# A change to a kernel

A Trainium2 kernel in Tile for eight cores. Each change is traced through the code before it is run; then its result is given, and at the end why.

## The inputs

From the reference program:

~~~python
kernel_name = 'mk_flamingo_gated_d2_seqx_r4_c39691'
~~~

The reference program's inputs, by name, type and shape, before any split over the cores:

~~~text
x: bfloat16 [2, 512, 1024]
ctx_4096: bfloat16 [2, 1024, 1024]
g_xattn: bfloat16 [2]
g_ffn: bfloat16 [2]
L0_xattn_x1_scale: bfloat16 [1]
L0_xattn_x1_zp: bfloat16 [1]
L0_xattn_x2_scale: bfloat16 [1]
L0_xattn_x2_zp: bfloat16 [1]
L0_ffn_W_org: bfloat16 [1024, 1024]
L0_ffn_lora_down: bfloat16 [8, 1024, 64]
L0_ffn_lora_up: bfloat16 [8, 64, 1024]
L0_ffn_lora_keys: bfloat16 [8, 128]
L0_ffn_Wq: bfloat16 [128, 1024]
L1_xattn_Wq: bfloat16 [1024, 1024]
L1_xattn_Wk: bfloat16 [1024, 256]
L1_xattn_Wv: bfloat16 [1024, 256]
L1_xattn_Wo: bfloat16 [1024, 1024]
L1_ffn_gate_w: bfloat16 [1025, 3]
L1_ffn_gate_b: bfloat16 [3]
L1_ffn_w1: bfloat16 [3, 1024, 1024]
L1_ffn_b1: bfloat16 [3, 1024]
L1_ffn_w2: bfloat16 [3, 1024, 1024]
L1_ffn_b2: bfloat16 [3, 1024]
~~~

## The kernel

This version passes the check below. Parts that the changes do not touch are left out, as marked.

~~~python
import contextlib
import math
import numpy as np
import concourse.bass as bass
import concourse.tile as tile
from concourse import mybir
from concourse.libnrt import PhysicalAddress
from concourse.kernels.custom_comms import subchip_allgather
from concourse.kernels.custom_comms.operand import DstId, remote_transfer
F32 = mybir.dt.float32
BF = mybir.dt.bfloat16
U8 = mybir.dt.uint8
# ... lines 13 to 17 left out
GROUPS = [list(range(8))]
N_ARMS = subchip_allgather.NODE * (1 if subchip_allgather.plan(4, 0) == subchip_allgather.plan(4, 1) else 4)
D = 1024
KT = 8
HD = 32
# ... lines 23 to 34 left out
def kernel(tc, ins, outs):
    nc = tc.nc
    out = outs[0]
    S, V, A, P, T = nc.sync, nc.vector, nc.scalar, nc.gpsimd, nc.tensor
    ident_np = np.eye(128, dtype=np.float32)
    tab = np.zeros((8, 128, 18), np.float32)
    for r in range(8):
        row = (r % 4) * 128 + np.arange(128)
        for R in range(8):
            tab[r, :, R] = float(R // 4 == r // 4)
            tab[r, :, 8 + R] = float(R == 4 * (r // 4))
        tab[r, :, 16] = (row < VL) / (VL * 1024.0)
# ... lines 47 to 52 stand in the diff
        xp = es.enter_context(tc.tile_pool(name="xp", bufs=2))
        sp = es.enter_context(tc.tile_pool(name="sp", bufs=2))
        ap_ = es.enter_context(tc.tile_pool(name="attn", bufs=3))
# ... lines 56 to 63 stand in the diff
            if gate:
                if len(flight) >= IN_FLIGHT:
                    tc.add_manual_dep(
                        d.ins, flight[-IN_FLIGHT].ins.name,
                        mybir.DependencyInfo(mybir.DependencyClass.Sync, mybir.DependencyReason.DATA),
                        reason="bounded loads in flight")
                flight.append(d)
            return d
        def load_w(name, ap, interleaved):
            t = wp.tile([128, KT, D], BF, name=name, tag="w")
            if interleaved:
                v = ap.rearrange("(n p k) c -> p n k c", n=2, k=4)
                for n in range(2):
                    for k in range(0, 4, 2):
                        ld(t[:, 4 * n + k:4 * n + k + 2, :], v[:, n, k:k + 2])
            else:
                v = ap.rearrange("(k p) c -> p k c", p=128)
                for k in range(0, KT, 2):
                    ld(t[:, k:k + 2, :], v[:, k:k + 2])
            return t
        early = wp.tile([128, 8 * D], BF, name="early", tag="w")
        craw = wp.tile([128, KT, D], BF, name="craw", tag="w")
        q2 = wp.tile([128, KT, D], BF, name="q2", tag="w")
        early2 = wp.tile([128, 8 * D], BF, name="early2", tag="w")
        wkv = early[:, 0:4096].rearrange("p (a k n) -> p a k n", a=2, k=KT)
        cT = early[:, 4096:6144].rearrange("p (k n) -> p k n", k=KT)
        lwq = early[:, 6144:7168]
        wTf = early[:, 7168:8192]
        wT = wTf.rearrange("p (k n) -> p k n", k=KT)
        q2u = early2[:, 0:4096].bitcast(U8).rearrange("p (k n) -> p k n", k=KT)
        wo_raw = early2[:, 4096:5120]
        kvo = early2[:, 5120:6144]
        q1b = early2[:, 6144:7168]
# ... lines 97 to 132 stand in the diff
        ld(gw_bf[:].rearrange("p (n k) c -> p n (k c)", n=2),
           ins["L1_ffn_gate_w"][0:D, :].rearrange("(n p k) c -> p n (k c)", n=2, k=4), gate=False)
        gwl = cp.tile([128, 6], BF, name="gwl")
        ld(gwl[:, 0:3], ins["L1_ffn_gate_w"][D:D + 1, :].to_broadcast([128, 3]), gate=False)
        ld(gwl[:, 3:6], ins["L1_ffn_gate_b"][None, :].to_broadcast([128, 3]), gate=False)
        b1r = cp.tile([24, 128], BF, name="b1r")
# ... lines 139 to 182 stand in the diff
            hT = xp.tile([128, KT, 128], BF, name="hT")
            pt = p1.tile([128, KT, 128], BF, name="pt", tag="b1")
            for n in range(2):
                for k in range(4):
                    T.transpose(pt[:, 4 * n + k, :], h[:, n * 512 + k:(n + 1) * 512:4], ident[:])
            if scale is None:
                V.tensor_copy(hT[:, 0:4, :], pt[:, 0:4, :])
                A.copy(hT[:, 4:8, :], pt[:, 4:8, :])
            else:
# ... lines 192 to 202 stand in the diff
        V.tensor_scalar(q1u[:], x_bf[:], qa[:, 0:1], qa[:, 1:2], ALU.mult, ALU.add)
        V.tensor_scalar(q1b[:], q1u[:], sc[:, 5:6], None, ALU.subtract)
        q1T = xp.tile([128, KT, 128], BF, name="hT")
# ... lines 206 to 260 stand in the diff
                T.matmul(ps_kv[:, g * 256:(g + 1) * 256], lhsT=wkv[:, 0, k, g * 128:(g + 1) * 128],
                         rhs=cT[:, k, :], start=k == 0, stop=k == KT - 1)
        for t in range(2):
# ... lines 264 to 270 stand in the diff
            for arm in tc.SwitchCoreId([mybir.EngineType.Pool], n=N_ARMS):
                me = subchip_allgather.plan(4, arm.node_id_4 & 1)[arm.pa.phys]
                cc.remote_dma_fused([
                    remote_transfer(
                        dst_ids=[DstId(rid=PhysicalAddress.from_phys(w.dst).rid, pnc=PhysicalAddress.from_phys(w.dst).pnc)],
                        dma_engine_mask=w.engines, remote_sem=cc.sems[0].sem, src=kvo, dst=kvs[:, me.rank, :])
# ... lines 277 to 315 stand in the diff
                for k in range(4):
                    for e in range(2):
                        T.matmul(pd[64 * e:64 * e + 64, j, :], lhsT=ldn[:, n, 2 * j + e, k, :], rhs=h1T[:, 4 * n + k, :],
                                 start=n + k == 0, stop=n + k == 4)
        pc = p1.tile([128, 64], F32, name="pc", tag="b1")
        T.matmul(pc[:], lhsT=ones_f[0:1, :], rhs=plall[0:1].rearrange("p r f -> p (r f)"), start=True, stop=True)
        lg = sp.tile([128, 8, 8], F32, name="lg")
        V.tensor_tensor(lg[:], pc[:].rearrange("p (r e) -> p e r", e=8), same_b[:, None, :].to_broadcast([128, 8, 8]), ALU.mult)
        ls = sp.tile([128, 8], F32, name="ls")
        V.reduce_sum(ls[:], lg[:], axis=AX.X)
        nmx = sp.tile([128, 1], F32, name="nmx")
        V.tensor_reduce(nmx[:], ls[:], AX.X, ALU.max, negate=True)
        ce = sp.tile([128, 8], F32, name="ce")
        cs = sp.tile([128, 1], F32, name="cs")
        A.activation(ce[:], ls[:], AF.Exp, bias=nmx[:], accum_out=cs[:])
        cr = sp.tile([128, 1], F32, name="cr")
        V.reciprocal(cr[:], cs[:])
        cf = sp.tile([128, 4], F32, name="cf")
        for hh in range(2):
            q = slice(64 * hh, 64 * hh + 64)
# ... lines 336 to 380 stand in the diff
                    ps = p2.tile([128, D], F32, name="psM", tag="b2")
                    for n in range(2):
                        T.matmul(ps[:, n * 512:(n + 1) * 512], lhsT=Q2[u][64 * i:64 * i + 64, j, :],
                                 rhs=K2[u][64 * i:64 * i + 64, n * 512:(n + 1) * 512], start=True, stop=True)
                    V.tensor_reduce(nms[u][:, j, i:i + 1], ps[:], AX.X, ALU.max, negate=True)
            else:
                pool, tag = (p2, "b2") if u == 0 and j % 2 else (pm, "m2")
                ps = pool.tile([128, 2, 512], F32, name="psM", tag=tag)
                for i in range(2):
                    T.matmul(ps[:, i, :], lhsT=Q2[u][64 * i:64 * i + 64, j, :],
                             rhs=K2[u][64 * i:64 * i + 64].rearrange("p (r c) -> p r c", r=4)[:, :, 0:128],
                             start=True, stop=True)
                V.tensor_reduce(nms[u][:, j, :], ps[:], AX.X, ALU.max, negate=True)
        def put_max(u, shift):
            V.tensor_scalar(m4z[u][:, :, 32:128:64], nms[u][:], shift, None, ALU.add)
            pt = p1.tile([128, 4, 128], F32, name="ptm", tag="b1")
            for j in range(4):
                T.matmul(pt[:, j, :], lhsT=m4z[u][:, j, :], rhs=ident[:], start=True, stop=True)
            V.tensor_tensor(Qm[u][:], pt[:], Q2[u][:], ALU.add)
        def attention(full, shift, ps_o):
            OT = xp.tile([128, KT, 128], BF, name="hT")
# ... lines 402 to 445 stand in the diff
        V.tensor_reduce(okr[:, 0:1], sums[:].rearrange("p u x -> p (u x)"), AX.X, ALU.min)
        V.tensor_reduce(okr[:, 1:2], sums[:].rearrange("p u x -> p (u x)"), AX.X, ALU.max)
        okf = sp.tile([128, 2], BF, name="okf")
        V.tensor_scalar(okf[:, 0:1], okr[:, 0:1], SUM_LO, None, ALU.is_ge)
        V.tensor_scalar(okf[:, 1:2], okr[:, 1:2], SUM_HI, None, ALU.is_le)
        pok = p1.tile([1, 2], F32, name="pok", tag="b1")
        T.matmul(pok[:], lhsT=ones_bf[:, 0:1], rhs=okf[:], start=True, stop=True)
        okt = sp.tile([1, 1], F32, name="okt")
        V.reduce_sum(okt[:], pok[:], axis=AX.X)
        oki = sp.tile([1, 1], I32, name="oki")
        V.tensor_copy(oki[:], okt[:])
# ... lines 457 to 498 stand in the diff
        gb = sp.tile([128, 5, 8], F32, name="gb")
        V.tensor_tensor(gb[:, 0:2], gv[:, 0:2], same_b[:, None, :].to_broadcast([128, 2, 8]), ALU.mult)
        V.tensor_tensor(gb[:, 2:5], gv[:, 2:5], first_b[:, None, :].to_broadcast([128, 3, 8]), ALU.mult)
        vts = sp.tile([128, 5], F32, name="vts")
        V.reduce_sum(vts[:], gb[:], axis=AX.X)
        rat = sp.tile([128, 1], F32, name="rat")
        V.tensor_scalar(rat[:], vts[:, 0:1], 1e-8, None, ALU.add)
        V.reciprocal(rat[:], rat[:])
        V.tensor_tensor(rat[:], rat[:], vts[:, 1:2], ALU.mult)
# ... lines 508 to 537 left out
        V.scalar_tensor_tensor(rk[:, 0:1], gt[:, 0:1], -1.0, gt[:, 1:2], ALU.mult, ALU.subtract)
        V.tensor_scalar(rk[:, 0:1], rk[:, 0:1], 2.0, None, ALU.add)
        V.scalar_tensor_tensor(rk[:, 1:2], gt[:, 0:1], 1.0, gt[:, 2:3], ALU.add, ALU.subtract)
        V.tensor_tensor(rk[:, 2:3], gt[:, 1:2], gt[:, 2:3], ALU.add)
        cgt = sp.tile([128, 2, 3], F32, name="cgt")
        V.tensor_scalar(cgt[:, 0, :], rk[:], 0.0, wv[:, 0:1], ALU.is_equal, ALU.mult)
        V.tensor_scalar(cgt[:, 1, :], rk[:], 1.0, wv[:, 1:2], ALU.is_equal, ALU.mult)
        cg = sp.tile([128, 3], F32, name="cg")
        V.tensor_tensor(cg[:], cgt[:, 0, :], cgt[:, 1, :], ALU.add)
# ... lines 547 to 560 stand in the diff
        for c in range(D // CH):
            s = slice(c * CH, (c + 1) * CH)
            pf = p2.tile([128, CH], F32, name="pf", tag="b2")
            T.matmul(pf[:], lhsT=identf[:], rhs=x3[:, s], start=True, stop=False)
            T.matmul(pf[:], lhsT=cTb[:], rhs=b2[:, s], start=False, stop=False)
            for e in range(3):
                for k in range(KT):
                    T.matmul(pf[:], lhsT=acts[e][:, k, :], rhs=w2[e][:, k, s], start=False, stop=e == 2 and k == KT - 1)
            V.tensor_copy(ofin[:, s], pf[:])
            with tc.collective(replica_groups=GROUPS, shared_outs=[oall[:, :, s]], sems=1, stream="o") as cc:
                inc = cc.remote_dma_broadcast_einops(oall[:, :, s], ofin[:, s], remote_sem=cc.sems[0], repeat="R p f -> S p R f")
                cc.wait_inc(cc.sems[0], inc, acquire=[oall[:, :, s]])
            S.dma_start(out=ov[:, :, s], in_=oall[:, :, s])
~~~

## The check

Each version is built for the chip and then run in the instruction-level simulator with its race detector on. The run must end, and the outputs must be finite and agree with the reference within bounds. A version can fail by a data race, a semaphore race, a deadlock, NaN or inf, wrong values, a read of memory that it has not written, or a refusal by the build. The simulator fills memory that was never written with NaN and refuses most reads of bytes that still belong to an earlier tile. Tile gives a tile its slot at its first write; tiles of one tag take their slots in the order in which the code first writes them, while other ready work may be reordered; a deadlock over slots is found when the kernel is built. The race detector takes semaphore waits and drains, with what follows from them, as order. Queue order serves between TensorE's matmuls and transposes, except in the row-tile case below; on another engine it does not order a compute instruction's write after an earlier compute instruction's read, whatever the distance. It also counts as data races, when nothing orders them, two engines on one PSUM bank and 32-partition quadrant, reads included; two matmuls from different row tiles of one tiling mode into one bank and quadrant; and two Pool instructions in which different Q7 cores both read or both write the same 16 partitions, the cores being counted from each operand's start partition. A wait on an engine's compute instruction covers its earlier compute instructions. Most reads of SBUF or PSUM bytes last written under another tensor's name are refused, padding included.

## Change 1, to the kernel above

~~~diff
--- before.py
+++ after.py
@@ -47,6 +47,7 @@
         tab[r, :, 17] = (row >= VL) / ((512 - VL) * 1024.0)
     ident_d = nc.inline_tensor(ident_np, name="ident_np")
     tab_d = nc.inline_tensor(tab.reshape(8 * 128, 18), name="tab_np")
+    ENG = mybir.EngineType
     with contextlib.ExitStack() as es:
         wp = es.enter_context(tc.tile_pool(name="wp", bufs=8))
         cp = es.enter_context(tc.tile_pool(name="cp", bufs=1))
@@ -56,8 +57,7 @@
         p2 = es.enter_context(tc.tile_pool(name="p2", bufs=2, space=PSUM))
         pm = es.enter_context(tc.tile_pool(name="pm", bufs=1, space=PSUM))
         p1 = es.enter_context(tc.tile_pool(name="p1", bufs=2, space=PSUM))
-        pidg = nc.gpsimd.partition_id()
-        pidt = nc.tensor.partition_id()
+        es.enter_context(tc.manual_schedule(engines={ENG.PE, ENG.DVE, ENG.Activation, ENG.Pool, ENG.SP}))
         flight = []
         def ld(dst, src, gate=True):
             d = S.dma_start(out=dst, in_=src)
@@ -97,36 +97,38 @@
         q1u = early2[:, 7168:7680].bitcast(U8)
         sc_bf = cp.tile([128, 8], BF, name="sc_bf")
         x_bf = cp.tile([128, D], BF, name="x_bf")
+        def ld_scale(eng, i, nm):
+            eng.dma_start(out=sc_bf[:, 4 + i:5 + i], in_=ins[nm][None, :].to_broadcast([128, 1]))
         ld(x_bf[:], ins["x"][0])
-        for i, nm in enumerate(("L0_xattn_x1_scale", "L0_xattn_x1_zp", "L0_xattn_x2_scale", "L0_xattn_x2_zp")):
-            (A, P)[i // 2].dma_start(out=sc_bf[:, 4 + i:5 + i], in_=ins[nm][None, :].to_broadcast([128, 1]))
+        ld_scale(A, 2, "L0_xattn_x2_scale")
+        ld_scale(A, 3, "L0_xattn_x2_zp")
+        ld_scale(A, 0, "L0_xattn_x1_scale")
+        ld_scale(S, 1, "L0_xattn_x1_zp")
+        ident = cp.tile([128, 128], BF, name="ident")
+        P.dma_start(out=ident[:], in_=ident_d[:, :])
         cv = ins["ctx_4096"][0].rearrange("(k p) n -> p k n", p=128)
         for k in range(KT):
             ld(craw[:, k, :], cv[:, k])
-        ident = cp.tile([128, 128], BF, name="ident")
-        P.dma_start(out=ident[:], in_=ident_d[:, :])
+            if k == 5:
+                for i, nm in enumerate(("g_xattn", "g_ffn")):
+                    ld(sc_bf[:, 2 * i:2 * i + 2], ins[nm][None, :].to_broadcast([128, 2]), gate=False)
         ld(wo_raw[:], ins["L0_ffn_W_org"][:, :])
         for a, nm in enumerate(("L1_xattn_Wk", "L1_xattn_Wv")):
             for k in range(0, KT, 4):
                 ld(wkv[:, a, k:k + 4], ins[nm].rearrange("(k p) n -> p k n", p=128)[:, k:k + 4])
-        for i, nm in enumerate(("g_xattn", "g_ffn")):
-            ld(sc_bf[:, 2 * i:2 * i + 2], ins[nm][None, :].to_broadcast([128, 2]), gate=False)
-        tabs = cp.tile([128, 18], F32, name="tabs")
-        P.dma_start(out=tabs[:], in_=tab_d[bass.ds(pidg * 128, 128), :])
-        same_b, first_b, vtm = tabs[:, 0:8], tabs[:, 8:16], tabs[:, 16:18]
         lkeys = cp.tile([8, 128], BF, name="lkeys")
         ld(lkeys[:], ins["L0_ffn_lora_keys"][:, :], gate=False)
         ld(lwq[:], ins["L0_ffn_Wq"][:, :])
         wTall = wp.tile([128, 8, KT * 128], BF, name="wTall", tag="w")
         lora = wp.tile([128, 2, KT, 512], BF, name="lora", tag="w")
-        ldv = ins["L0_ffn_lora_down"].rearrange("e (n p k) r -> p n e k r", n=2, k=4)
-        lupv = ins["L0_ffn_lora_up"].rearrange("e r n -> (e r) n").rearrange("(j p) n -> p j n", p=128)
-        lup = lora[:, 1].rearrange("p k n -> p (k n)").rearrange("p (j n) -> p j n", j=4)
+        ldv = ins["L0_ffn_lora_down"].rearrange("e (n p k) r -> p n e (k r)", n=2, k=4)
         ldn = lora[:, 0].rearrange("p k n -> p (k n)").rearrange("p (n e k r) -> p n e k r", n=2, e=8, k=4)
         for n in range(2):
             for e in range(0, 8, 4):
-                ld(ldn[:, n, e:e + 4].rearrange("p e k r -> p e (k r)"), ldv[:, n, e:e + 4].rearrange("p e k r -> p e (k r)"))
-        for j in range(0, 4, 1):
+                ld(ldn[:, n, e:e + 4].rearrange("p e k r -> p e (k r)"), ldv[:, n, e:e + 4])
+        lupv = ins["L0_ffn_lora_up"].rearrange("e r n -> (e r) n").rearrange("(j p) n -> p j n", p=128)
+        lup = lora[:, 1].rearrange("p k n -> p (k n)").rearrange("p (j n) -> p j n", j=4)
+        for j in range(4):
             ld(lup[:, j], lupv[:, j])
         wq = load_w("wq", ins["L1_xattn_Wq"], True)
         gw_bf = cp.tile([128, KT, 3], BF, name="gw_bf")
@@ -139,44 +141,65 @@
         ld(b1r[:], ins["L1_ffn_b1"].rearrange("e (k p) -> (e k) p", p=128), gate=False)
         b2 = cp.tile([3, D], BF, name="b2")
         ld(b2[:], ins["L1_ffn_b2"][:, :], gate=False)
+        wqp = wp.tile([128, KT, D], BF, name="wqp", tag="w")
+        wo = load_w("wo", ins["L1_xattn_Wo"], False)
+        w1 = [load_w(f"w1_{e}", ins["L1_ffn_w1"][e], True) for e in range(3)]
+        w2 = [load_w(f"w2_{e}", ins["L1_ffn_w2"][e], False) for e in range(3)]
+        K2 = [cp.tile([128, D], BF, name=f"K2_{u}") for u in range(4)]
+        V2 = cp.tile([128, KT, 8, HD + 1], BF, name="V2")
+        m4z = [cp.tile([128, 4, 128], BF, name=f"m4z{u}") for u in range(4)]
+        Q2 = [cp.tile([128, 4, 128], BF, name=f"Q2_{u}") for u in range(4)]
+        Qm = [cp.tile([128, 4, 128], BF, name=f"Qm_{u}") for u in range(4)]
+        ones_bf = cp.tile([128, 128], BF, name="ones_bf")
+        ones_f = cp.tile([128, 128], F32, name="ones_f")
         nhalf = cp.tile([128, 1], F32, name="nhalf")
+        pay = cp.tile([8, 2, 8], F32, name="pay")
+        junk = cp.tile([128, D], BF, name="junk")
+        V.memset(m4z[0][:], 0.0)
+        V.memset(ones_bf[:], 1.0)
         V.memset(nhalf[:], -0.5)
-        ones_bf = cp.tile([128, 128], BF, name="ones_bf")
-        V.memset(ones_bf[:], 1.0)
-        ones_f = cp.tile([128, 128], F32, name="ones_f")
+        V.memset(pay[:], 0.0)
         V.memset(ones_f[:], 1.0)
-        pay = cp.tile([8, 2, 8], F32, name="pay")
-        V.memset(pay[:], 0.0)
-        sc = cp.tile([128, 8], F32, name="sc")
-        V.tensor_copy(sc[:, 4:8], sc_bf[:, 4:8])
-        rs = cp.tile([128, 2], F32, name="rs")
-        V.reciprocal(rs[:, 0:2], sc[:, 4:8:2])
+        for u in range(1, 4):
+            V.memset(m4z[u][:], 0.0)
+        for u in range(2):
+            for i in range(2):
+                V.memset(Q2[u][64 * i + 32:64 * i + 64], 0.0)
+        A.activation(junk[:, 0:1], ones_f[:, 0:1], AF.Exp)
+        warm = pm.tile([128, 512], F32, name="warm", tag="m2")
+        for _ in range(14):
+            T.matmul(warm[:], lhsT=ones_bf[:], rhs=m4z[0][:].rearrange("p j q -> p (j q)"), start=True, stop=True)
         identf = cp.tile([128, 128], F32, name="identf")
-        def gemm(ps, hT, w, first=True, last=True):
-            for n in range(2):
-                for k in range(KT):
-                    T.matmul(ps[:, n * 512:(n + 1) * 512], lhsT=hT[:, k, :], rhs=w(k, n),
-                             start=first and k == 0, stop=last and k == KT - 1)
-        def stats(src):
-            st = sp.tile([128, 2, 6], F32, name="st")
-            for i in range(2):
-                V.bn_stats(st[:, i, :], src[:, i * 512:(i + 1) * 512])
+        tabs = cp.tile([128, 18], F32, name="tabs")
+        same_b, first_b, vtm = tabs[:, 0:8], tabs[:, 8:16], tabs[:, 16:18]
+        def bn(src, st, i):
+            V.bn_stats(st[:, i, :], src[:, i * 512:(i + 1) * 512])
+        def stats_end(st):
             mv = sp.tile([128, 2], F32, name="mv")
             V.bn_aggr(mv[:], st[:])
             ve = sp.tile([128, 1], F32, name="ve")
             V.tensor_scalar(ve[:], mv[:, 1:2], 1e-5, None, ALU.add)
             rstd = sp.tile([128, 1], F32, name="rstd")
             P.tensor_tensor(rstd[:], ve[:], nhalf[:], ALU.pow)
+            return mv, rstd
+        def neg_mean(mv, rstd):
             nmr = sp.tile([128, 1], F32, name="nmr")
             V.tensor_scalar(nmr[:], mv[:, 0:1], rstd[:], -1.0, ALU.mult, ALU.mult)
-            return mv, rstd, nmr
-        def layer_norm(ps, name):
+            return nmr
+        def normalise(src, mv, rstd, nmr):
+            h = xp.tile([128, D], BF, name="h")
+            V.tensor_scalar(h[:, 0:512], src[:, 0:512], mv[:, 0:1], rstd[:], ALU.subtract, ALU.mult)
+            A.activation(h[:, 512:D], src[:, 512:D], AF.Identity, scale=rstd[:], bias=nmr[:])
+            return h
+        def layer_norm(ps, mid=None):
             xt = xp.tile([128, D], F32, name="xres")
+            st = sp.tile([128, 2, 6], F32, name="st")
             A.copy(xt[:, 0:512], ps[:, 0:512])
-            mv, rstd, nmr = stats(ps)
-            h = xp.tile([128, D], BF, name="h")
-            V.tensor_scalar(h[:, 0:512], ps[:, 0:512], mv[:, 0:1], rstd[:], ALU.subtract, ALU.mult)
-            A.activation(h[:, 512:D], ps[:, 512:D], AF.Identity, scale=rstd[:], bias=nmr[:])
+            bn(ps, st, 0)
+            bn(ps, st, 1)
+            mv, rstd = stats_end(st)
+            nmr = neg_mean(mv, rstd)
+            h = normalise(ps, mv, rstd, nmr)
             A.copy(xt[:, 512:D], ps[:, 512:D])
             return xt, h, rstd, nmr
         def transpose_h(h, scale=None):
@@ -192,11 +215,30 @@
                 V.tensor_scalar(hT[:, 0:4, :], pt[:, 0:4, :], scale, None, ALU.mult)
                 A.activation(hT[:, 4:8, :], pt[:, 4:8, :], AF.Copy, scale=scale)
             return hT
-        def residual(ps, xt, stop=False):
+        def residual(ps, xt):
             for n in range(2):
                 s = slice(n * 512, (n + 1) * 512)
-                T.matmul(ps[:, s], lhsT=identf[:], rhs=xt[:, s], start=True, stop=stop)
-        _, rstd, nmr = stats(x_bf)
+                T.matmul(ps[:, s], lhsT=identf[:], rhs=xt[:, s], start=True, stop=False)
+        st = sp.tile([128, 2, 6], F32, name="st")
+        bn(x_bf, st, 0)
+        bn(x_bf, st, 1)
+        sc = cp.tile([128, 8], F32, name="sc")
+        rs = cp.tile([128, 2], F32, name="rs")
+        V.tensor_copy(sc[:, 6:8], sc_bf[:, 6:8])
+        V.reciprocal(rs[:, 1:2], sc[:, 6:7])
+        def quant(k, eng):
+            if eng is A:
+                A.activation(q2u[:, k, :], craw[:, k, :], AF.Identity, scale=rs[:, 1:2], bias=sc[:, 7:8])
+            else:
+                P.tensor_scalar(q2u[:, k, :], craw[:, k, :], rs[:, 1:2], sc[:, 7:8], ALU.mult, ALU.add)
+        def center(k):
+            V.tensor_scalar(q2[:, k, :], q2u[:, k, :], sc[:, 7:8], None, ALU.subtract)
+        mv, rstd = stats_end(st)
+        quant(0, A)
+        quant(1, P)
+        V.tensor_copy(sc[:, 4:6], sc_bf[:, 4:6])
+        V.reciprocal(rs[:, 0:1], sc[:, 4:5])
+        nmr = neg_mean(mv, rstd)
         qa = sp.tile([128, 2], F32, name="qa")
         V.tensor_scalar(qa[:, 0:1], rstd[:], rs[:, 0:1], None, ALU.mult)
         V.tensor_scalar(qa[:, 1:2], nmr[:], rs[:, 0:1], sc[:, 5:6], ALU.mult, ALU.add)
@@ -206,55 +248,69 @@
         pt = p1.tile([128, KT, 128], BF, name="pt", tag="b1")
         for k in range(KT):
             T.transpose(pt[:, k, :], q1b[:, k * 128:(k + 1) * 128], ident[:])
+        quant(2, A)
+        quant(3, P)
+        center(0)
         V.tensor_copy(q1T[:, 0:4, :], pt[:, 0:4, :])
         A.copy(q1T[:, 4:8, :], pt[:, 4:8, :])
-        for k in range(KT):
-            if k % 2 == 0:
-                A.activation(q2u[:, k, :], craw[:, k, :], AF.Identity, scale=rs[:, 1:2], bias=sc[:, 7:8])
-            else:
-                P.tensor_scalar(q2u[:, k, :], craw[:, k, :], rs[:, 1:2], sc[:, 7:8], ALU.mult, ALU.add)
-            V.tensor_scalar(q2[:, k, :], q2u[:, k, :], sc[:, 7:8], None, ALU.subtract)
+        center(1)
+        quant(4, A)
+        quant(5, P)
+        center(2)
+        center(3)
+        quant(6, A)
+        quant(7, P)
+        P.dma_start(out=identf[:], in_=ident_d[:, :])
+        pidg = nc.gpsimd.partition_id()
+        P.dma_start(out=tabs[:], in_=tab_d[bass.ds(pidg * 128, 128), :])
+        pidt = nc.tensor.partition_id()
+        kk = (pidt % 4) * 2
+        ps_a = p2.tile([128, D], F32, name="ps_a", tag="b2")
+        def g1(k):
+            for n in range(2):
+                T.matmul(ps_a[:, n * 512:(n + 1) * 512], lhsT=q1T[:, k, :], rhs=q2[:, k, n * 512:(n + 1) * 512],
+                         start=k == 0, stop=k == KT - 1)
+        for k in range(5):
+            g1(k)
+        center(4)
+        pt = p1.tile([128, KT, 128], BF, name="pt", tag="b1")
+        for n in range(2):
+            for k in range(4):
+                T.transpose(pt[:, 4 * n + k, :], wo_raw[:, n * 512 + k:(n + 1) * 512:4], ident[:])
+        A.copy(wT[:], pt[:])
+        center(5)
+        center(6)
+        center(7)
+        g1(5)
+        g1(6)
+        cts = []
+        for t in range(2):
+            pt = p1.tile([128, KT, 128], BF, name="pt", tag="b1")
+            for k in range(KT):
+                T.transpose(pt[:, k, :], craw[:, bass.ds(kk + t, 1), k * 128:(k + 1) * 128].rearrange("p a n -> p (a n)"), ident[:])
+            A.copy(cT[:, :, t * 128:(t + 1) * 128], pt[:])
+            if t == 0:
+                g1(7)
         V.tensor_copy(sc[:, 0:4], sc_bf[:, 0:4])
         tg = cp.tile([128, 4], F32, name="tg")
         A.activation(tg[:], sc[:, 0:4], AF.Tanh)
         c1 = cp.tile([128, 1], F32, name="c1")
         V.tensor_scalar(c1[:], tg[:, 0:1], sc[:, 4:5], sc[:, 6:7], ALU.mult, ALU.mult)
-        V.tensor_copy(identf[:], ident[:])
-        ps_a = p2.tile([128, D], F32, name="ps_a", tag="b2")
-        for k in range(KT):
-            for n in range(2):
-                T.matmul(ps_a[:, n * 512:(n + 1) * 512], lhsT=q1T[:, k, :], rhs=q2[:, k, n * 512:(n + 1) * 512],
-                         start=k == 0, stop=k == KT - 1)
         x1 = xp.tile([128, D], F32, name="xres")
+        st = sp.tile([128, 2, 6], F32, name="st")
         for n in range(2):
             s = slice(n * 512, (n + 1) * 512)
             V.scalar_tensor_tensor(x1[:, s], ps_a[:, s], c1[:], x_bf[:, s], ALU.mult, ALU.add)
-        K2 = [cp.tile([128, D], BF, name=f"K2_{u}") for u in range(4)]
-        V2 = cp.tile([128, KT, 8, HD + 1], BF, name="V2")
-        m4z = [cp.tile([128, 4, 128], BF, name=f"m4z{u}") for u in range(4)]
-        Q2 = [cp.tile([128, 4, 128], BF, name=f"Q2_{u}") for u in range(4)]
-        Qm = [cp.tile([128, 4, 128], BF, name=f"Qm_{u}") for u in range(4)]
-        for u in range(4):
-            for i in range(2):
-                P.memset(K2[u][64 * i + 32:64 * i + 64, :], 1.0)
-                P.memset(Q2[u][64 * i + 32:64 * i + 64], 0.0)
-            P.memset(m4z[u][:], 0.0)
-        P.memset(V2[:, :, :, HD:HD + 1], 1.0)
-        pt = p1.tile([128, KT, 128], BF, name="pt", tag="b1")
-        for n in range(2):
-            for k in range(4):
-                T.transpose(pt[:, 4 * n + k, :], wo_raw[:, n * 512 + k:(n + 1) * 512:4], ident[:])
-        A.copy(wT[:], pt[:])
+        bn(x1, st, 0)
+        bn(x1, st, 1)
         with tc.collective(replica_groups=GROUPS, shared_outs=[wTall[:]], sems=1, stream="w") as cc:
             inc = cc.remote_dma_broadcast_einops(wTall[:], wTf, remote_sem=cc.sems[0], repeat="R p f -> S p R f")
             cc.wait_inc(cc.sems[0], inc, acquire=[wTall[:]])
         wTv = wTall[:].rearrange("p r (k o) -> p r k o", k=KT)
-        kk = (pidt % 4) * 2
-        for t in range(2):
-            pt = p1.tile([128, KT, 128], BF, name="pt", tag="b1")
-            for k in range(KT):
-                T.transpose(pt[:, k, :], craw[:, bass.ds(kk + t, 1), k * 128:(k + 1) * 128].rearrange("p a n -> p (a n)"), ident[:])
-            A.copy(cT[:, :, t * 128:(t + 1) * 128], pt[:])
+        for u in range(3):
+            for i in range(2):
+                P.memset(K2[u][64 * i + 32:64 * i + 64, :], 1.0)
+        mv, rstd = stats_end(st)
         ps_kv = pm.tile([128, 1024], F32, name="ps_kv", tag="m2")
         for g in range(2):
             for k in range(KT):
@@ -264,7 +320,37 @@
             for k in range(KT):
                 T.matmul(ps_kv[:, 512 + t * 256:512 + (t + 1) * 256], lhsT=cT[:, k, t * 128:(t + 1) * 128],
                          rhs=wkv[:, 1, k, :], start=k == 0, stop=k == KT - 1)
+        nmr = neg_mean(mv, rstd)
+        h1 = normalise(x1, mv, rstd, nmr)
+        h1T = transpose_h(h1, tg[:, 2:3])
         A.copy(kvo[:], ps_kv[:])
+        pk = p1.tile([128, 8], BF, name="pk", tag="b1")
+        T.transpose(pk[:], lkeys[:], ident[0:8, 0:8])
+        kT = cp.tile([128, 8], BF, name="kT")
+        V.tensor_copy(kT[:], pk[:])
+        phs = p1.tile([128, KT], F32, name="phs", tag="b1")
+        for n in range(2):
+            for k in range(4):
+                T.matmul(phs[:, 4 * n + k:4 * n + k + 1], lhsT=h1[:, n * 512 + k:(n + 1) * 512:4], rhs=ones_bf[:, 0:1],
+                         start=True, stop=True)
+        hs = sp.tile([128, KT], F32, name="hs")
+        V.tensor_copy(hs[:], phs[:])
+        pg = p1.tile([128, KT, 8], F32, name="pg", tag="b1")
+        for n in range(2):
+            for k in range(4):
+                T.matmul(pg[:, 4 * n + k, :], lhsT=lwq[:, n * 512 + k:(n + 1) * 512:4], rhs=kT[:], start=True, stop=True)
+        Gm = cp.tile([128, KT, 8], F32, name="Gm")
+        V.tensor_scalar(Gm[:], pg[:], 1.0 / (512.0 * math.sqrt(128.0)), None, ALU.mult)
+        ps_b = p2.tile([128, D], F32, name="ps_b", tag="b2")
+        residual(ps_b, x1)
+        pl = p1.tile([1, 8], F32, name="pl", tag="b1")
+        for k in range(KT):
+            T.matmul(pl[:], lhsT=hs[:, k:k + 1], rhs=Gm[:, k, :], start=k == 0, stop=k == KT - 1)
+        V.tensor_copy(pay[0:1, 0, :], pl[:])
+        plall = cp.tile([8, 8, 8], F32, name="plall")
+        with tc.collective(replica_groups=GROUPS, shared_outs=[plall[:]], sems=1, stream="s") as cc:
+            inc = cc.remote_dma_broadcast_einops(plall[:], pay[:, 0, :], remote_sem=cc.sems[0], repeat="R p f -> S p R f")
+            cc.wait_inc(cc.sems[0], inc, acquire=[plall[:]])
         kvs = cp.tile([128, 4, 1024], BF, name="kvs")
         with tc.collective(replica_groups=GROUPS, shared_outs=[kvs[:]], sems=2, stream="kv") as cc:
             passed = cc.remote_sem_update_broadcast(cc.sems[1]).ins
@@ -277,39 +363,16 @@
                     for w in me.writes])
             cc.wait_inc(cc.sems[0], 16, acquire=[kvs[:]])
             cc.wait_inc(cc.sems[1], passed.remote_sem_inc(), acquire=[kvs[:]])
-        pk = p1.tile([128, 8], BF, name="pk", tag="b1")
-        T.transpose(pk[:], lkeys[:], ident[0:8, 0:8])
-        kT = cp.tile([128, 8], BF, name="kT")
-        V.tensor_copy(kT[:], pk[:])
-        pg = p1.tile([128, KT, 8], F32, name="pg", tag="b1")
+        for i in range(2):
+            P.memset(K2[3][64 * i + 32:64 * i + 64, :], 1.0)
+        P.memset(V2[:, :, :, HD:HD + 1], 1.0)
+        for u in range(2, 4):
+            for i in range(2):
+                P.memset(Q2[u][64 * i + 32:64 * i + 64], 0.0)
         for n in range(2):
-            for k in range(4):
-                T.matmul(pg[:, 4 * n + k, :], lhsT=lwq[:, n * 512 + k:(n + 1) * 512:4], rhs=kT[:], start=True, stop=True)
-        Gm = cp.tile([128, KT, 8], F32, name="Gm")
-        V.tensor_scalar(Gm[:], pg[:], 1.0 / (512.0 * math.sqrt(128.0)), None, ALU.mult)
-        mv, rstd, nmr = stats(x1)
-        h1 = xp.tile([128, D], BF, name="h")
-        V.tensor_scalar(h1[:, 0:512], x1[:, 0:512], mv[:, 0:1], rstd[:], ALU.subtract, ALU.mult)
-        A.activation(h1[:, 512:D], x1[:, 512:D], AF.Identity, scale=rstd[:], bias=nmr[:])
-        h1T = transpose_h(h1, tg[:, 2:3])
-        phs = p1.tile([128, KT], F32, name="phs", tag="b1")
-        for n in range(2):
-            for k in range(4):
-                T.matmul(phs[:, 4 * n + k:4 * n + k + 1], lhsT=h1[:, n * 512 + k:(n + 1) * 512:4], rhs=ones_bf[:, 0:1],
-                         start=True, stop=True)
-        hs = sp.tile([128, KT], F32, name="hs")
-        V.tensor_copy(hs[:], phs[:])
-        pl = p1.tile([1, 8], F32, name="pl", tag="b1")
-        for k in range(KT):
-            T.matmul(pl[:], lhsT=hs[:, k:k + 1], rhs=Gm[:, k, :], start=k == 0, stop=k == KT - 1)
-        V.tensor_copy(pay[0:1, 0, :], pl[:])
-        plall = cp.tile([8, 8, 8], F32, name="plall")
-        with tc.collective(replica_groups=GROUPS, shared_outs=[plall[:]], sems=1, stream="s") as cc:
-            inc = cc.remote_dma_broadcast_einops(plall[:], pay[:, 0, :], remote_sem=cc.sems[0], repeat="R p f -> S p R f")
-            cc.wait_inc(cc.sems[0], inc, acquire=[plall[:]])
-        ps_b = p2.tile([128, D], F32, name="ps_b", tag="b2")
-        residual(ps_b, x1)
-        gemm(ps_b, h1T, lambda k, n: wTv[:, 4 * n:4 * n + 4, k, :], first=False, last=False)
+            for k in range(KT):
+                T.matmul(ps_b[:, n * 512:(n + 1) * 512], lhsT=h1T[:, k, :], rhs=wTv[:, 4 * n:4 * n + 4, k, :],
+                         start=False, stop=False)
         pd = p1.tile([128, 4, 128], F32, name="pd", tag="b1")
         for j in range(4):
             for n in range(2):
@@ -336,45 +399,46 @@
             V.tensor_scalar(cf[q, :], ce[q, hh:8:2], cr[q, :], None, ALU.mult)
         hlT = cp.tile([128, 4, 128], BF, name="hlT")
         for j in range(4):
-            V.tensor_scalar(hlT[:, j, :], pd[:, j, :], cf[:, j:j + 1], None, ALU.mult)
+            if j % 2:
+                A.activation(hlT[:, j, :], pd[:, j, :], AF.Copy, scale=cf[:, j:j + 1])
+            else:
+                V.tensor_scalar(hlT[:, j, :], pd[:, j, :], cf[:, j:j + 1], None, ALU.mult)
         for n in range(2):
             for j in range(4):
                 T.matmul(ps_b[:, n * 512:(n + 1) * 512], lhsT=hlT[:, j, :], rhs=lup[:, j, n * 512:(n + 1) * 512],
                          start=False, stop=j == 3)
-        wqp = wp.tile([128, KT, D], BF, name="wqp", tag="w")
-        for k in range(KT):
-            for g in range(2):
-                (V if (k + g) % 2 else P).tensor_copy(
+        def put_k(u, cpy):
+            g, a = u // 2, u % 2
+            for i in range(2):
+                cpy(K2[u][64 * i:64 * i + HD, :].rearrange("p (r c) -> p r c", r=4),
+                    kvs[64 * i + 32 * a:64 * i + 32 * a + HD, :, g * 256:(g + 1) * 256])
+        def put_v(r4, cpy):
+            cpy(V2[:, 2 * r4:2 * r4 + 2].rearrange("p t v c -> p (t v) c")[:, :, 0:HD],
+                kvs[:, r4, 512:1024].rearrange("p (x d) -> p x d", d=HD))
+        x2, h2, _, _ = layer_norm(ps_b)
+        put_k(0, P.tensor_copy)
+        for r4 in range(4):
+            put_v(r4, P.tensor_copy)
+        for u in range(1, 4):
+            put_k(u, P.tensor_copy)
+        h2T = transpose_h(h2)
+        for g in range(2):
+            for k in range(KT):
+                V.tensor_copy(
                     wqp[:, k, g * 512:(g + 1) * 512].rearrange("p (j l d) -> p j l d", j=4, l=4),
                     wq[:, k, g * 512:(g + 1) * 512].rearrange("p (l j d) -> p j l d", j=4, l=4),
                 )
-        for g in range(2):
-            for a in range(2):
-                for i in range(2):
-                    P.tensor_copy(
-                        K2[2 * g + a][64 * i:64 * i + HD, :].rearrange("p (r c) -> p r c", r=4),
-                        kvs[64 * i + 32 * a:64 * i + 32 * a + HD, :, g * 256:(g + 1) * 256])
-        for r4 in range(4):
-            P.tensor_copy(
-                V2[:, 2 * r4:2 * r4 + 2].rearrange("p t v c -> p (t v) c")[:, :, 0:HD],
-                kvs[:, r4, 512:1024].rearrange("p (x d) -> p x d", d=HD))
-        wo = load_w("wo", ins["L1_xattn_Wo"], False)
-        w1 = [load_w(f"w1_{e}", ins["L1_ffn_w1"][e], True) for e in range(3)]
-        w2 = [load_w(f"w2_{e}", ins["L1_ffn_w2"][e], False) for e in range(3)]
-        x2, h2, _, _ = layer_norm(ps_b, "h2")
-        h2T = transpose_h(h2)
-        for g in range(2):
             pq = p1.tile([128, 4, 128], F32, name="pq", tag="b1")
-            for j in range(4):
-                for k in range(KT):
+            for k in range(KT):
+                for j in range(4):
                     T.matmul(pq[:, j, :], lhsT=wqp[:, k, g * 512 + j * 128:g * 512 + (j + 1) * 128], rhs=h2T[:, k, :],
-                             start=k == 0, stop=k == KT - 1)
+                             start=k + j == 0, stop=k + j == KT + 2)
             for i in range(2):
                 A.activation(Q2[2 * g][64 * i:64 * i + 32], pq[64 * i:64 * i + 32], AF.Copy, scale=HD ** -0.5)
-                V.tensor_scalar(Q2[2 * g + 1][64 * i:64 * i + 32], pq[64 * i + 32:64 * i + 64], HD ** -0.5, None, ALU.mult)
+            for i in range(2):
+                A.activation(Q2[2 * g + 1][64 * i:64 * i + 32], pq[64 * i + 32:64 * i + 64], AF.Copy, scale=HD ** -0.5)
         nms = [cp.tile([128, 4, 2], F32, name=f"nm{u}") for u in range(4)]
         sums = cp.tile([128, 4, 8], F32, name="sums")
-        x3s = []
         def row_max(u, j, full):
             if full:
                 for i in range(2):
@@ -402,44 +466,66 @@
             for j in range(4):
                 row_max(0, j, full)
             put_max(0, shift)
-            for u in range(4):
-                g, a = u // 2, u % 2
-                po = p1.tile([128, 8, HD + 1], F32, name="po", tag="b1")
-                pts = [None] * KT
-                def pv(kt):
-                    for i in range(2):
-                        for j in range(4):
-                            T.matmul(po[:, 4 * i + j, :], lhsT=pts[kt][:, i, j * 128:(j + 1) * 128],
-                                     rhs=V2[:, kt, 4 * g + a + 2 * i, :], start=kt + i + j == 0, stop=kt + i + j == KT + 3)
-                for kt in range(KT):
-                    ps = p2.tile([128, 2, 512], F32, name="psS", tag="b2")
-                    for i in range(2):
-                        T.matmul(ps[:, i, :], lhsT=K2[u][64 * i:64 * i + 64, kt * 128:(kt + 1) * 128],
-                                 rhs=Qm[u][64 * i:64 * i + 64].rearrange("p j q -> p (j q)"), start=True, stop=True)
-                    pts[kt] = ap_.tile([128, 2, 512], BF, name="PT")
-                    A.activation(pts[kt][:], ps[:], AF.Exp)
-                    if kt > 0:
-                        pv(kt - 1)
-                    if u < 3 and kt in (0, 1, 3, 5):
-                        row_max(u + 1, (0, 1, 3, 5).index(kt), full)
-                    if u < 3 and kt == 6:
-                        put_max(u + 1, shift)
-                    if u == 3 and kt == 2:
-                        if ps_o is None:
-                            ps_o = pm.tile([128, D], F32, name="ps_o", tag="m2")
-                        residual(ps_o, x2)
-                pv(KT - 1)
-                V.tensor_copy(sums[:, u, :], po[:, :, HD])
+            pts, po, Ous = {}, {}, {}
+            korder = (0, 1, 2, 3, 4, 6, 5, 7)
+            def wo_part(ks):
+                for n in range(2):
+                    for k in ks:
+                        T.matmul(ps_o[:, n * 512:(n + 1) * 512], lhsT=OT[:, k, :], rhs=wo[:, k, n * 512:(n + 1) * 512],
+                                 start=False, stop=k == 7)
+            def scores(u, kt):
+                ps = p2.tile([128, 2, 512], F32, name="psS", tag="b2")
+                for i in range(2):
+                    T.matmul(ps[:, i, :], lhsT=K2[u][64 * i:64 * i + 64, kt * 128:(kt + 1) * 128],
+                             rhs=Qm[u][64 * i:64 * i + 64].rearrange("p j q -> p (j q)"), start=True, stop=True)
+                pts[u, kt] = ap_.tile([128, 2, 512], BF, name="PT")
+                A.activation(pts[u, kt][:], ps[:], AF.Exp)
+            def pv(u, kt):
+                if kt == 0:
+                    po[u] = p1.tile([128, 8, HD + 1], F32, name="po", tag="b1")
+                for i in range(2):
+                    for j in range(4):
+                        T.matmul(po[u][:, 4 * i + j, :], lhsT=pts[u, kt][:, i, j * 128:(j + 1) * 128],
+                                 rhs=V2[:, kt, 4 * (u // 2) + u % 2 + 2 * i, :], start=kt + i + j == 0,
+                                 stop=kt + i + j == KT + 3)
+            def divide(u):
+                V.tensor_copy(sums[:, u, :], po[u][:, :, HD])
                 rc = sp.tile([128, 8], F32, name="rc")
                 V.reciprocal(rc[:], sums[:, u, :])
                 V.tensor_scalar(rc[:], rc[:], tg[:, 1:2], None, ALU.mult)
-                Ou = ap_.tile([128, 8, HD], BF, name="Ou")
-                V.tensor_tensor(Ou[:], po[:, :, 0:HD], rc[:, :, None].to_broadcast([128, 8, HD]), ALU.mult)
+                Ous[u] = ap_.tile([128, 8, HD], BF, name="Ou")
+                V.tensor_tensor(Ous[u][:], po[u][:, :, 0:HD], rc[:, :, None].to_broadcast([128, 8, HD]), ALU.mult)
+            def put_o(u):
                 pto = p1.tile([128, 2, 128], BF, name="pto", tag="b1")
                 for i in range(2):
-                    T.transpose(pto[:, i, :], Ou[:, 4 * i:4 * i + 4, :].rearrange("p j d -> p (j d)"), ident[:])
-                V.tensor_copy(OT[:, 4 * g + a:4 * g + a + 3:2, :], pto[:])
-            gemm(ps_o, OT, lambda k, n: wo[:, k, n * 512:(n + 1) * 512], first=False)
+                    T.transpose(pto[:, i, :], Ous[u][:, 4 * i:4 * i + 4, :].rearrange("p j d -> p (j d)"), ident[:])
+                k0 = 4 * (u // 2) + u % 2
+                V.tensor_copy(OT[:, k0:k0 + 3:2, :], pto[:])
+            seq = [(u, kt) for u in range(4) for kt in range(KT)]
+            for ix, (u, kt) in enumerate(seq):
+                scores(u, kt)
+                if kt == 1 and u > 0:
+                    put_o(u - 1)
+                if ix > 0:
+                    pv(*seq[ix - 1])
+                    if kt == 0:
+                        divide(u - 1)
+                if u < 3 and kt in (1, 2, 4, 5):
+                    row_max(u + 1, (1, 2, 4, 5).index(kt), full)
+                if u < 3 and kt == 7:
+                    put_max(u + 1, shift)
+                if u == 3 and kt == 2:
+                    if ps_o is None:
+                        ps_o = pm.tile([128, D], F32, name="ps_o", tag="m2")
+                    residual(ps_o, x2)
+                if u == 3 and kt == 4:
+                    wo_part(korder[0:3])
+                if u == 3 and kt == 6:
+                    wo_part(korder[3:6])
+            pv(3, KT - 1)
+            divide(3)
+            put_o(3)
+            wo_part(korder[6:8])
             return ps_o
         ps_o = attention(False, -SHIFT, None)
         okr = sp.tile([128, 2], F32, name="okr")
@@ -457,42 +543,42 @@
         n_ok = nc.values_load(oki[:], min_val=0, max_val=256)
         with tc.If(n_ok < 256):
             attention(True, 0.0, ps_o)
-        x3, h3, rstd, nmr = layer_norm(ps_o, "h3")
+        x3, h3, rstd, nmr = layer_norm(ps_o)
         h3T = transpose_h(h3)
+        rsum = sp.tile([128, 1], F32, name="rsum")
+        A.activation(junk[:], x3[:], AF.Abs, scale=rstd[:], bias=nmr[:], accum_out=rsum[:])
         pgl = p1.tile([128, 4], F32, name="pgl", tag="b1")
         for k in range(KT):
             T.matmul(pgl[:, 0:3], lhsT=h3T[:, k, :], rhs=gw_bf[:, k, :], start=k == 0, stop=k == KT - 1)
-        junk = cp.tile([128, D], BF, name="junk")
-        rsum = sp.tile([128, 1], F32, name="rsum")
-        A.activation(junk[:], x3[:], AF.Abs, scale=rstd[:], bias=nmr[:], accum_out=rsum[:])
         gwlf = cp.tile([128, 6], F32, name="gwlf")
         V.tensor_copy(gwlf[:], gwl[:])
         glg = sp.tile([128, 3], F32, name="glg")
         V.tensor_tensor(glg[:], pgl[:, 0:3], gwlf[:, 3:6], ALU.add)
         V.tensor_copy(pay[0:1, 1, 2:5], glg[0:1, :])
-        pst = p1.tile([1, 2], F32, name="pst", tag="b1")
-        T.matmul(pst[:], lhsT=rsum[:], rhs=vtm, start=True, stop=True)
-        V.tensor_copy(pay[0:1, 1, 0:2], pst[:])
-        gall = cp.tile([8, 8, 8], F32, name="gall")
-        with tc.collective(replica_groups=GROUPS, shared_outs=[gall[:]], sems=1, stream="s") as cc:
-            inc = cc.remote_dma_broadcast_einops(gall[:], pay[:, 1, :], remote_sem=cc.sems[0], repeat="R p f -> S p R f")
-            cc.wait_inc(cc.sems[0], inc, acquire=[gall[:]])
         b1f = cp.tile([128, 24], F32, name="b1f")
         pb = p1.tile([128, 24], BF, name="pb", tag="b1")
         T.transpose(pb[:], b1r[:], ident[0:24, 0:24])
         V.tensor_copy(b1f[:], pb[:])
-        acts = []
-        for e, fn in ((0, AF.Tanh), (1, AF.Gelu), (2, AF.Silu)):
-            aT = cp.tile([128, KT, 128], BF, name=f"aT{e}")
-            for fh in range(2):
-                pp = p1.tile([128, 4, 128], F32, name="pp", tag="b1")
-                for f4 in range(4):
-                    f = 4 * fh + f4
-                    for k in range(KT):
-                        T.matmul(pp[:, f4, :], lhsT=w1[e][:, k, f * 128:(f + 1) * 128], rhs=h3T[:, k, :],
-                                 start=k == 0, stop=k == KT - 1)
-                    A.activation(aT[:, f, :], pp[:, f4, :], fn, bias=b1f[:, 8 * e + f:8 * e + f + 1])
-            acts.append(aT)
+        gall = cp.tile([8, 8, 8], F32, name="gall")
+        acts = [cp.tile([128, KT, 128], BF, name=f"aT{e}") for e in range(3)]
+        fns = (AF.Tanh, AF.Gelu, AF.Silu)
+        def up(e, fh):
+            pp = p1.tile([128, 4, 128], F32, name="pp", tag="b1")
+            for f4 in range(4):
+                f = 4 * fh + f4
+                for k in range(KT):
+                    T.matmul(pp[:, f4, :], lhsT=w1[e][:, k, f * 128:(f + 1) * 128], rhs=h3T[:, k, :],
+                             start=k == 0, stop=k == KT - 1)
+                A.activation(acts[e][:, f, :], pp[:, f4, :], fns[e], bias=b1f[:, 8 * e + f:8 * e + f + 1])
+        up(0, 0)
+        pst = pm.tile([1, 2], F32, name="pst", tag="m2")
+        T.matmul(pst[:], lhsT=rsum[:], rhs=vtm, start=True, stop=True)
+        V.tensor_copy(pay[0:1, 1, 0:2], pst[:])
+        with tc.collective(replica_groups=GROUPS, shared_outs=[gall[:]], sems=1, stream="s") as cc:
+            inc = cc.remote_dma_broadcast_einops(gall[:], pay[:, 1, :], remote_sem=cc.sems[0], repeat="R p f -> S p R f")
+            cc.wait_inc(cc.sems[0], inc, acquire=[gall[:]])
+        up(0, 1)
+        up(1, 0)
         pgb = pm.tile([128, 512], F32, name="pgb", tag="m2")
         T.matmul(pgb[:, 0:64], lhsT=ones_f[0:1, :], rhs=gall[0:1].rearrange("p r f -> p (r f)"), start=True, stop=True)
         gv = pgb[:, 0:64].rearrange("p (r f) -> p f r", f=8)
@@ -547,14 +633,22 @@
         dg = cp.tile([128, 3, 128], F32, name="dg")
         for e in range(3):
             V.tensor_scalar(dg[:, e, :], identf[:], cg[:, e:e + 1], None, ALU.mult)
+        up(1, 1)
         crep = pm.tile([128, 3, 128], F32, name="crep", tag="m2")
         T.matmul(crep[:], lhsT=ones_f[:], rhs=dg[:], start=True, stop=True)
         pcT = p1.tile([3, 128], F32, name="pcT", tag="b1")
         T.transpose(pcT[:], cg[:], identf[:])
         cTb = cp.tile([3, 128], BF, name="cTb")
         V.tensor_copy(cTb[:], pcT[:])
-        for e in range(3):
-            V.tensor_tensor(acts[e][:], acts[e][:], crep[:, e, None, :].to_broadcast([128, KT, 128]), ALU.mult)
+        def scale_act(e):
+            for fh in range(2):
+                q = slice(4 * fh, 4 * fh + 4)
+                V.tensor_tensor(acts[e][:, q], acts[e][:, q], crep[:, e, None, :].to_broadcast([128, 4, 128]), ALU.mult)
+        scale_act(0)
+        scale_act(1)
+        up(2, 0)
+        up(2, 1)
+        scale_act(2)
         oall = wp.tile([128, 8, D], BF, name="oall", tag="w")
         ofin = cp.tile([128, D], BF, name="ofin")
         ov = out.rearrange("b (r p) n -> p (b r) n", p=128)
~~~

### Trace

1. The diff, hunk by hunk.
   - Hunks 1 and 2: `ENG` is added, `tc.manual_schedule` is entered for five engines, and the two `partition_id()` reads move down.
   - Hunk 3: the DMAs into `sc_bf` columns 5 to 7 change queue. `ident` loads earlier, and the gate scalars load inside the `craw` loop.
   - Hunk 4: all weight tiles (tag `w`) and constants come early. Some memsets move to V, `warm` (pm, `m2`) gets 14 matmuls, and the norm helpers are split.
   - Hunks 5 to 7: `stats` is written out. `quant`, `center` and `g1` interleave over `q2u`, `q2` and `ps_a` (p2, `b2`).
   - Hunks 8 to 10: `h1`, the router and `ps_b` move ahead of the `kv` collective; the remaining memsets follow it.
   - Hunk 11: `hlT` is split over A and V, `put_k` and `put_v` are on Pool, and `pq` has its loops swapped.
   - Hunk 12: attention becomes one pipeline over 32 `(u, kt)` pairs.
   - Hunks 13 and 14: `up`, `pst` (now pm, `m2`) and `scale_act` are interleaved.

2. Warm-up. `V.memset(m4z[0][:], 0.0)` and `V.memset(ones_bf[:], 1.0)` stand before the 14 matmuls, so both operands are written. `warm` is one bank of a two-bank slot and nothing reads it. `ps_kv` takes the slot afterwards, and its groups run one after another with `start=k == 0`. The table warmer reads `ones_f[:, 0:1]`, which is memset above it. This closes.

3. Loads. `ident_d` is F32. `ident` is BF, and that casting DMA stays on `P`; the Trainium skill's DMA page allows a cast only from GpSimd. `identf` is F32 to F32 and is also on `P`. The `sc_bf` loads on A and S are BF columns through `to_broadcast`, with no cast. V reads columns 6:8 and 4:6 after the DMAs that write them.

4. First norm. `bn(x_bf, st, 0)` and `bn(x_bf, st, 1)` write both halves of `st`, and `stats_end(st)` reads them. `rs[:, 1:2]` and `sc[:, 6:8]` are written before `quant(0, A)` and `quant(1, P)`. `sc[:, 4:6]` and `rs[:, 0:1]` are written before `qa`. This closes.

5. `quant` and `center`, in the order in which the code traces them: quant 0 and 1; the `q1b` chain and its transposes; quant 2 and 3; `center(0)`; the `q1T` copies; `center(1)`; quant 4 and 5; `center(2)`; `center(3)`; quant 6 and 7; the two DMAs; the id reads; then the first group of `g1`. Each `center(k)` follows its own `quant(k)`, so all `q2u` reads are sound. At this point `q2[:, 0:4, :]` has been written and `q2[:, 4:8, :]` has not.

6. The consumers of `q2`. The lines are
   `for k in range(5):` / `g1(k)` / `center(4)`.
   Trip k=0 reads `rhs=q2[:, 0, n * 512:(n + 1) * 512]`, written by `center(0)`. Trip k=2 reads block 2, written by `center(2)`. Trip k=3 reads block 3, written by `center(3)`. The last trip is k=4, whose two matmuls read `q2[:, 4, 0:512]` and `q2[:, 4, 512:1024]`. The question is who has written those bytes.

7. The only writer of `q2` in the printed code is `V.tensor_scalar(q2[:, k, :], q2u[:, k, :], sc[:, 7:8], None, ALU.subtract)` inside `center`. The call with k=4 is the line after the loop. The old loop over all eight k, which wrote `q2` wholly before any matmul, is removed. The dependency tracker goes by what was traced earlier, so `g1(4)` has no producer for block 4 to wait on. `center(4)` instead becomes a write after a read, ordered behind `g1(4)`.

8. Could block 4 hold anything valid? `q2` is a tag `w` tile in a pool with `bufs=8`, and it comes among the first of that tag, after `early` and `craw`. Its slot is therefore fresh and holds no older data. Could a schedule run `center(4)` first? The recorded edge points from the read to the write, and the PE and DVE orders are manual, so no schedule does. The read of unwritten SBUF is certain on all eight cores. The bytes are the NaN fill.

9. The other trips: `g1(5)` and `g1(6)` follow `center(5)`, `center(6)` and `center(7)`, and `g1(7)` comes after the first `cT` copy. Those three are sound. Block 4 is the only one read ahead of its writer.

10. `pq`, where `start=k + j == 0` fires only for k=0, j=0. That clears the bits of the whole bank; j=1 to 3 at k=0 then find clear bits and overwrite, and later k add. The Trainium skill's PSUM page describes this idiom for disjoint columns. `stop` fires at k=7, j=3. This is sound.

11. Slots in attention. The `b1` order around a change of u is `po[u]`, `ptm` for u+1, `pto` for u, `po[u+1]`. With two slots, `pto` and `po[u+1]` need those of `po[u]` and `ptm`; `divide(u)` releases `po[u]` at (u+1, 0), one trip before `put_o(u)` at (u+1, 1). The `Qm` add has read `ptm` by then. No cycle forms. `ps_o` takes `m2` at u=3, kt=2, after the last `row_max` at u=2, kt=5.

12. `wo_part` takes k 0, 1, 2, then 3, 4, 6, then 5, 7. `put_o(2)` fills blocks 4 and 6 at (3, 1), ahead of the second part at kt=6. `put_o(3)` fills 5 and 7 before the last part. `stop` falls on k=7, the last. These reads are written in time.

13. Tail. `pst` takes `m2` after `layer_norm(ps_o)` has read `ps_o`; `pgb` and `crep` follow in turn. `scale_act(2)` follows both `up(2, ...)` calls. Nothing breaks.

14. Weighing. The finding of steps 6 to 8 comes early, holds on every schedule, and precedes every collective. The fault itself is a matmul reading SBUF that nothing has written. The forecast is a failure by a read of never-written memory, at `g1(4)` ahead of `center(4)`.

Verdict before the run: it reads memory that it has not written, or goes out of bounds (chance of passing: 3 in 100).

### Result

The version deadlocked.

~~~text
concourse.bass_interp.DeadlockException: Deadlock detected!
Tile w1_2_191 (needed by I-192, InstDMACopy from kernel.py::63) is waiting for a slot of tag 'w' of pool 'wp' (bufs=8); all of that tag's slots are held by craw_121, early2_123, early_120, lora_152, w1_0_181, w1_1_186, wo_176, wq_161.
If the tiles on a line above must be live at the same time, raise bufs= for their tag or give some of them another tag.
Core 0, ins I-193, InstDMACopy from kernel.py::63 deadlocked waiting for instruction I-192, InstDMACopy from kernel.py::63 to start in instruction I-193
Core 0, ins I-194, InstDMACopy from kernel.py::63 deadlocked waiting for instruction I-193, InstDMACopy from kernel.py::63 to start in instruction I-194
Core 0, ins I-199, InstDMACopy from kernel.py::63 deadlocked waiting for instruction I-192, InstDMACopy from kernels/tile_own_057dcea35d1
~~~

## Trying a fix

The message, cut at its end, has `w1_2` waiting through load I-192; all eight `w` slots are held by `craw`, `early2`, `early`, `lora`, `wq`, `wo`, `w1_0` and `w1_1`. The change moved the `wo`, `w1` and `w2` loads ahead of `center(0)`, the first write of `q2`. In first-write order `w1_2` is ninth and `q2` comes behind `w2_2`. But `craw` is freed only by transposes behind `g1` on PE, and `g1` needs `q2`: a cycle. If these seven loads stay together, `q2`, `wTall` and `wqp` must come before them. Moving only past `wTall` would leave `wq` plus seven weights filling eight slots ahead of `wqp`; hence the place after the `wqp` copies. Separately, steps 6 to 8 rightly find `g1(4)` before `center(4)`; that order is mended too.

~~~diff
--- before.py
+++ after.py
@@ -143,7 +143,4 @@
         ld(b2[:], ins["L1_ffn_b2"][:, :], gate=False)
         wqp = wp.tile([128, KT, D], BF, name="wqp", tag="w")
-        wo = load_w("wo", ins["L1_xattn_Wo"], False)
-        w1 = [load_w(f"w1_{e}", ins["L1_ffn_w1"][e], True) for e in range(3)]
-        w2 = [load_w(f"w2_{e}", ins["L1_ffn_w2"][e], False) for e in range(3)]
         K2 = [cp.tile([128, D], BF, name=f"K2_{u}") for u in range(4)]
         V2 = cp.tile([128, KT, 8, HD + 1], BF, name="V2")
@@ -271,7 +268,7 @@
                 T.matmul(ps_a[:, n * 512:(n + 1) * 512], lhsT=q1T[:, k, :], rhs=q2[:, k, n * 512:(n + 1) * 512],
                          start=k == 0, stop=k == KT - 1)
+        center(4)
         for k in range(5):
             g1(k)
-        center(4)
         pt = p1.tile([128, KT, 128], BF, name="pt", tag="b1")
         for n in range(2):
@@ -438,4 +435,7 @@
             for i in range(2):
                 A.activation(Q2[2 * g + 1][64 * i:64 * i + 32], pq[64 * i + 32:64 * i + 64], AF.Copy, scale=HD ** -0.5)
+        wo = load_w("wo", ins["L1_xattn_Wo"], False)
+        w1 = [load_w(f"w1_{e}", ins["L1_ffn_w1"][e], True) for e in range(3)]
+        w2 = [load_w(f"w2_{e}", ins["L1_ffn_w2"][e], False) for e in range(3)]
         nms = [cp.tile([128, 4, 2], F32, name=f"nm{u}") for u in range(4)]
         sums = cp.tile([128, 4, 8], F32, name="sums")
~~~

The first eight tiles are now `craw`, `early2`, `early`, `lora`, `wq`, `q2`, `wTall` and `wqp`. The seven weights then reuse every slot but that of `wqp`, each freed by work traced earlier, and `oall` takes that last one after `pq`. No tile is added, so the space total stands. `center(4)` now precedes `g1(4)`. The risk left is a second fault hidden behind the build deadlock, in the manual order around the collectives or in the reordered PSUM tiles. Chance of passing: 72 in 100.

The patched version passed the check.

The run confirms the two mends together: all tiles of tag `w` get slots and the check passes, though the patched version was not run on a chip. The patch cures the deadlock and gives up the early place of the `wo`, `w1` and `w2` loads. `wo`, `w1` and two `w2` tiles could instead follow the `lup` matmuls, with the third after the `wqp` copies. No run tested the `center(4)` move alone.

## Why change 1 failed

The rule stated under the check decides: a tile takes its slot at its first write, and tiles of one tag are first written in code order. `tc.manual_schedule` also fixes PE order, so the first reader of `q2` cannot be passed by the work that would free `craw`.

Before the change, `q2`, `wTall` and `wqp` were first written before `wo`, making exactly eight with `craw`, `early2`, `early`, `lora` and `wq`. `wo` then waited for a tile that could finish.

A second rule bears on `g1(4)`: a read waits for writers traced before it. A writer traced after it, as `center(4)` was, is ordered behind it.

On a chip. The build stops while the instructions are being ordered, so no program exists and nothing reaches a chip.

The trace in hindsight. Step 8 went wrong: it says that `q2` "comes among the first of that tag" and that its slot "is therefore fresh". That took the order of the `tile()` calls for the order of first writes. Counting first writes in the printed code puts `q2` thirteenth for eight slots, and with the cycle through `craw` and `g1` it never gets one.

Step 1 numbers fourteen hunks where the printed diff has twelve, so its numbers from hunk 7 on do not match. It noted that all weight tiles "come early", but no later step visited `load_w("wo", ...)` or the `w1` and `w2` lines. Step 5 lists both DMAs before both id reads, but `pidg` is read before the `tabs` DMA that uses it; nothing turns on that. Step 11 checked slots only for PSUM tags. Step 8's claim that the read "is certain on all eight cores" and step 14's that the finding "holds on every schedule" fall too, since no schedule was completed.

Steps 6 and 7 did see a second fault in the code, but the build stops before it can show. The patched version lacks it, with `center(4)` moved above the loop.

To carry over. When loads are hoisted above compute in a pool with a shared tag, list the tag's tiles by first write, not by `tile()` call. Check that every tile past `bufs` can get a slot from a holder whose uses do not wait, directly or through an engine's fixed order, for a tile still in line.
